# A change to a kernel

A Trainium2 kernel in raw Bass. Each change is traced through the code before it is run; then its result is given, and at the end why.

## The inputs

From the reference program:

~~~python
kernel_name = 'mk_adaln_d1_jaxref_r4_9b2dc8'
~~~

The reference program's inputs, by name, type and shape:

~~~text
L0_attn_x: float32 [4, 512, 512]
L0_attn_ln1_g: float32 [512]
L0_attn_ln1_b: float32 [512]
L0_attn_ln2_g: float32 [512]
L0_attn_ln2_b: float32 [512]
L0_attn_tm_decay: float32 [512]
L0_attn_tm_first: float32 [512]
L0_attn_tm_mk: float32 [1, 1, 512]
L0_attn_tm_mv: float32 [1, 1, 512]
L0_attn_tm_mr: float32 [1, 1, 512]
L0_attn_Wk: float32 [512, 512]
L0_attn_Wv: float32 [512, 512]
L0_attn_Wr: float32 [512, 512]
L0_attn_Wo: float32 [512, 512]
L0_attn_cm_mk: float32 [1, 1, 512]
L0_attn_cm_mr: float32 [1, 1, 512]
L0_attn_Wkey: float32 [2048, 512]
L0_attn_Wval: float32 [512, 2048]
L0_attn_Wcr: float32 [512, 512]
L0_ffn_Wsh_up: float32 [2, 512, 256]
L0_ffn_Wsh_down: float32 [2, 256, 512]
L0_ffn_Wrt_up: float32 [16, 512, 256]
L0_ffn_Wrt_down: float32 [16, 256, 512]
L0_ffn_W_router: float32 [512, 16]
L0_c: float32 [4, 512]
L0_wmod: float32 [512, 3072]
~~~

## The kernel

This version passes the check below. Parts that the changes do not touch are left out, as marked.

~~~python
from contextlib import ExitStack
import concourse.bass as bass
from concourse import mybir
F32 = mybir.dt.float32
F32R = mybir.dt.float32r
BF16 = mybir.dt.bfloat16
I32 = mybir.dt.int32
ALU = mybir.AluOpType
ACT = mybir.ActivationFunctionType
AX = mybir.AxisListType
P = 128
H = 512
KT = H // P
NB = 4
T = 512
TT = T // P
NT = NB * TT
F = 4 * H
MF = F // P
EPS = 1e-5
UNIT = KT * H
HALF = UNIT // 2
NE = 16
NS = NB * T * 2 // P + NE
FULL = NB * T * 2 // P
# ... lines 26 to 32 stand in the diff
NG = 8
NSILU = 4
# ... lines 35 to 38 left out
    def __init__(self, sem, step=1):
        self.sem, self.step, self.n = sem, step, 0
# ... lines 41 to 44 left out
def adaln_block(nc, x_d, c_d, wmod_d, vecs_d, wtm_d, wcm_d, wrt_d, wex_d, out_d):
    top = ExitStack()
    with top:
        def sem(name):
            return top.enter_context(nc.semaphore(name))
        def sbuf(stack, name, shape, dt=F32):
            return stack.enter_context(nc.sbuf_tensor(name, shape, dt))
# ... lines 52 to 67 left out
        gates = sbuf(top, "gates", [P, 2, NT])
        pos = sbuf(top, "pos", [P, 2, NT], I32)
        tab = sbuf(top, "tab", [1, 2, NSX], I32)
        tend = sbuf(top, "tend", [1, NE + 1], I32)
# ... lines 72 to 82 left out
        overlay = ExitStack()
# ... lines 84 to 87 left out
        overlay = ExitStack()
# ... lines 89 to 136 left out
        ps2 = ExitStack()
# ... lines 138 to 140 left out
        last_ps = psum(ps2, "last_ps", [P, 512])
        ph2.close()
# ... lines 143 to 153 stand in the diff
        overlay = ExitStack()
        sbuf(overlay, "ex_w_head6", [P, RING - 1, 2, UNIT], F32R)
        ht1 = sbuf(overlay, "ht1", [P, 2, KT, T], F32R)
        overlay.close()
        overlay = ExitStack()
        sbuf(overlay, "ex_w_head4", [P, BASE + 2, 2, UNIT], F32R)
        bsb = sbuf(overlay, "bsb", [P, NT - SB * TT, H])
        overlay.close()
        overlay = ExitStack()
# ... lines 163 to 174 stand in the diff
        tends = sbuf(ph3, "tends", [P, NE])
        begin = sbuf(ph3, "begin", [P, NE])
        edge = sbuf(ph3, "edge", [P, NE, NB])
        shift = sbuf(ph3, "shift", [P, NE * NB + 1])
        jump = sbuf(ph3, "jump", [P, NE * NB])
        picked = sbuf(ph3, "picked", [P, NE * NB])
        cols = sbuf(ph3, "cols", [P, 2])
        ecol = sbuf(ph3, "ecol", [P, 2])
        total = sbuf(ph3, "total", [1, 1])
# ... lines 184 to 209 left out
        ph4 = ExitStack()
        sbuf(ph4, "ex_w4", [P, RING, 2, UNIT], F32R)
        sbuf(ph4, "ht4", [P, 2, KT, T], F32R)
        sbuf(ph4, "x4m4", [P, 2, T])
        xsT = sbuf(ph4, "xsT", [P, 2, 2, KT, P], F32R)
        mbT = sbuf(ph4, "mbT", [P, 2, 2, 2, P], F32R)
# ... lines 216 to 222 stand in the diff
        xs_ps = [psum(ps4, f"xs_ps{i}", [P, KT, P]) for i in range(2)]
        up4_ps = [psum(ps4, f"up4_ps{i}", [P, 512]) for i in range(2)]
        tm_ps = psum(ps4, "tm_ps", [P, KT, P])
        dn4_ps = [psum(ps4, f"dn4_ps{i}", [P, 512]) for i in range(2)]
        ph4.close()
        ps4.close()
        ps5 = ExitStack()
# ... lines 230 to 235 left out
        s_wmod = [sem(f"s_wmod{i}") for i in range(6)]
# ... lines 237 to 241 left out
        s_whi = sem("s_whi")
        s_wlo = sem("s_wlo")
# ... lines 244 to 286 left out
        s_up = sem("s_up")
# ... lines 288 to 290 left out
        s_dn = sem("s_dn")
        s_gsh = sem("s_gsh")
        s_base = sem("s_base")
        s_gb = sem("s_gb")
# ... lines 295 to 300 stand in the diff
        s_col = sem("s_col")
        s_tabps = sem("s_tabps")
        s_tab = sem("s_tab")
        s_scat = [sem(f"s_scat{i}") for i in range(TT + 2)]
# ... lines 305 to 328 left out
        s_kk = sem("s_kk")
# ... lines 330 to 332 left out
        s_kv = sem("s_kv")
# ... lines 334 to 341 left out
        s_x4 = sem("s_x4")
# ... lines 343 to 375 left out
        w_of = {"K": wkv_w[:, 0], "V": wkv_w[:, 1], "R": wro_w[:, 0], "O": wro_w[:, 1], "S": wro_w[:, 2]}
        w_load_order = ["K", "V", "R", "O", "S"]
# ... lines 378 to 384 left out
        raw_order += [("S", NB - 1), ("X", NB - 1)]
        split_order = [r for r in raw_order if r[0] != "X"]
# ... lines 387 to 406 stand in the diff
            return before + 32 * (t // NG + 1)
        def ring_slot(e):
            return BASE + e % ERING
# ... lines 410 to 413 left out
        def dn_of(t):
            return dn_ps[t % 4] if t < SB * TT else dn5_ps[(t - SB * TT) % 6]
# ... lines 416 to 422 stand in the diff
            return [mm_count("K", NB - 1, 3), mm_count("V", NB - 1, 3), mm_count("R", NB - 1, 3),
                    mm_count("O", NB - 1, 3), mm_count("O", NB - 1, 3)] + 3 * [mm_count("S", NB - 1, 3)]
# ... lines 425 to 428 left out
        def wait_hT_free(eng, kind, b, k):
            i = turns.index((kind, b))
            if i:
                k0, b0 = turns[i - 1]
                eng.wait_ge(s_raw, split_count("R" if k0 == 1 else "S", b0, k))
# ... lines 434 to 462 left out
        def _(sp):
            sp.dma_start(cT[:, :, :], c_d).then_inc(s_small, 16)
            for i in (1, 0):
                sp.dma_start(wmod[:, i], wmod_d[i]).then_inc(s_wmod[i], 16)
# ... lines 467 to 481 left out
            def load_half(n, src):
                if n >= 2:
                    sp.wait_ge(s_whi, n - 1)
                    sp.wait_ge(s_wlo, n - 1)
                sp.dma_start(stage[:, n % 2], src).then_inc(s_stage[n % 2], 16)
# ... lines 487 to 493 left out
            for i in row_order[2:]:
                sp.dma_start(wmod[:, i], wmod_d[i]).then_inc(s_wmod[i], 16)
# ... lines 496 to 604 left out
            def load_x2(b, j):
                t = b * TT + j
                if b:
                    sp.wait_ge(s_x4, t - TT + 1)
# ... lines 609 to 619 left out
            def store_x4(t):
                sp.wait_ge(s_x4, t + 1)
# ... lines 622 to 626 left out
            def load_ht(b):
                for i in range(2):
                    sp.wait_ge(s_h5Tst[i], 32 * (b + 1))
                if b == 0:
                    sp.wait_ge(s_kk, (NB - 1) * MF + 12)
                elif b == 1:
                    sp.wait_ge(s_kvt, TT)
                elif b == 2:
                    sp.wait_ge(s_up, KT)
                else:
                    sp.wait_ge(s_dn, SB * TT)
                for k in range(KT):
                    sp.dma_start(ht_of(b)[:, 1, k].bitcast(F32), h5T_s[b, :, k, :]).then_inc(s_h5r[b % 2], 16)
            def load_gb(b):
                if b:
                    sp.wait_ge(s_gsh, b * TT)
# ... lines 643 to 657 stand in the diff
                    sp.wait_ge(s_scat[j], 32 * (b + 1))
            load_ga(0)
# ... lines 660 to 663 left out
            for b in range(1, NB):
# ... lines 665 to 672 left out
                store_h5T((b - 1) * TT + 3)
                load_base(b, [2, 3])
# ... lines 675 to 701 stand in the diff
            sp.wait_ge(s_tab, 1)
            def rows(a, q):
                return a.rearrange("(s p) h -> s p h", p=P)[bass.ds(q, 1)].rearrange("s p h -> (s p) h")
            def tile_of(q):
                return sp.value_load(tab[0:1, 1, bass.ds(q, 1)], min_val=0, max_val=NSX - 1)
            def load_xs(q, par, wait=None):
                tile = tile_of(q)
                if wait is not None:
                    sp.wait_ge(s_tx, wait)
                sp.dma_start(xsb[:, par], rows(xs_s, tile)).then_inc(s_xs[par], 16)
            def store_y(q, par, count):
                tile = tile_of(q)
                sp.wait_ge(s_y4, count)
                sp.dma_start(rows(ys_s, tile), ysb[:, par]).then_inc(s_yst[par], 16)
# ... lines 716 to 729 stand in the diff
            sp.wait_ge(s_yst[1], pairs * 16 + 16)
            sp.sem_inc(s_end, 1)
# ... lines 732 to 736 left out
        def _(pe):
            def modulation(i, bank):
                pe.wait_ge(s_wmod[i], 16)
# ... lines 740 to 742 left out
            def first_rows(i):
                pe.wait_ge(s_wmod[i], 16)
# ... lines 745 to 767 left out
            def channels_out(s, b, tiles=range(KT)):
                m_ = mix[:, mix_slot(s, b)]
                if b == 0:
                    n = 2 * (w_load_order.index(s) + 1)
                    pe.wait_ge(s_whi, n)
                    pe.wait_ge(s_wlo, n)
# ... lines 774 to 783 left out
            def tokens_out(s, b, tiles=range(TT)):
                if b == 0:
                    n = 2 * (w_load_order.index(s) + 1)
                    pe.wait_ge(s_whi, n)
                    pe.wait_ge(s_wlo, n)
# ... lines 789 to 845 left out
            def key(g):
# ... lines 847 to 854 left out
                if b == 0 and m % KT == 0:
                    pe.wait_ge(s_whi, 10 + 2 * (u + 1))
                    pe.wait_ge(s_wlo, 10 + 2 * (u + 1))
# ... lines 858 to 865 left out
                mm.then_inc(s_kk, 1)
            def value(g):
                b, m = divmod(g, MF)
                u = 2 * (m // KT) + 1
                if b == 0 and m % KT == 0:
                    pe.wait_ge(s_whi, 10 + 2 * (u + 1))
                    pe.wait_ge(s_wlo, 10 + 2 * (u + 1))
# ... lines 873 to 882 left out
                mm.then_inc(s_kv, 1)
            def last_values():
                pe.wait_ge(s_sihi, NB * MF)
                pe.wait_ge(s_silo, NB * MF)
                for j in range(TT):
                    for g in (NB * MF - 2, NB * MF - 1):
# ... lines 889 to 892 left out
                        if j == TT - 1 and m < MF - 1:
                            mm.then_inc(s_kv, 1)
# ... lines 895 to 907 left out
            def prefix_sums(b):
                pe.wait_ge(s_cho, b + 1)
                c = chosen[:, :, :].rearrange("p t e -> p (t e)")
                pe.matmul(pf_ps[:, 0], upper[:, :], c, start=True, stop=True)
                pe.matmul(pf_ps[:, 1].rearrange("p (e t) -> p e t", t=TT),
                          onesb[:, :].to_broadcast([P, P]), chosen[:, :, :].rearrange("p t e -> p e t"),
                          start=True, stop=True)\
                    .then_inc(s_pf, 1)
# ... lines 916 to 942 left out
            def shared_up(b, tiles=range(KT)):
                for m in tiles:
# ... lines 945 to 947 left out
                    else:
                        pe.wait_ge(s_silo, NB * MF)
                    if m == 0 and b == SB:
                        pe.wait_ge(s_txhi, pairs * 2 + 2)
                        pe.wait_ge(s_txlo, pairs * 2 + 2)
                    if n == 0:
                        pe.wait_ge(s_whi, 28)
                        pe.wait_ge(s_wlo, 28)
# ... lines 956 to 961 left out
                    mm.then_inc(s_up, 1)
            def shared_down(b, tiles, parts):
                if b == 0 and 0 in tiles:
                    pe.wait_ge(s_whi, 30)
                    pe.wait_ge(s_wlo, 30)
                for j in tiles:
                    t = b * TT + j
                    if 0 in parts:
                        if t == SB * TT:
                            pe.wait_ge(s_g4, pairs * 2 + 1)
                            pe.wait_ge(s_tmhi, pairs * 2 + 1)
                            pe.wait_ge(s_tmlo, pairs * 2 + 1)
                            pe.wait_ge(s_y4, pairs * 2 + 1 + AHEAD)
                        if t >= SB * TT:
                            if t >= SB * TT + 6:
                                pe.wait_ge(s_gsh, t - 5)
                        elif t >= 4:
                            pe.wait_ge(s_gsh, t - 3)
                        else:
                            pe.wait_ge(s_kvr, NT - TT + j + 1)
                    for k in parts:
                        if j == 0:
                            pe.wait_ge(s_midhi, b * KT + k + 1)
                            pe.wait_ge(s_midlo, b * KT + k + 1)
                        a = [mid_of(b)[:, i, k, j * P:(j + 1) * P] for i in range(2)]
                        w = [ex_w[:, 1, i, k * H:(k + 1) * H] for i in range(2)]
                        mm = mm3(pe, dn_of(t)[:, :], a, w, k == 0, k == KT - 1)
                    if KT - 1 in parts:
                        mm.then_inc(s_dn, 1)
# ... lines 991 to 995 left out
            last = NT - TT
            first, rest, every = range(KT - 1), [KT - 1], range(KT)
            shared_up(0, [0, 1])
            turn5(last)
            shared_up(0, [2])
            router(last)
            turn5(last + 1)
# ... lines 1003 to 1023 stand in the diff
                pe.wait_ge(s_xs[par], xs_count)
                if free_count is not None:
# ... lines 1026 to 1030 left out
            def expert_of(q):
                both = pe.value_load(tab[0:1, 0, bass.ds(q, 1)], min_val=0, max_val=8 * NE - 1)
# ... lines 1033 to 1065 left out
            first = expert_of(0)
# ... lines 1067 to 1069 left out
            pairs = pe.value_load(tend[0:1, NE:NE + 1], min_val=NE // 2, max_val=NS // 2)
# ... lines 1071 to 1090 left out
        def _(dve):
            own = Count(s_dve)
            def done(ins):
                dve.wait_ge(s_dve, own.up(ins))
            dve.memset(hT[:, :, 0:1], 0.0).then_inc(s_const, 1)
            dve.wait_ge(s_csil, 1)
            dve.tensor_tensor(cT[:, :, :], cT[:, :, :], sgc[:, :, :], ALU.mult).then_inc(s_csil, 1)
# ... lines 1098 to 1119 left out
            def first_norm_c(b):
# ... lines 1121 to 1125 left out
                for j in range(TT):
                    dve.scalar_tensor_tensor(out=xb[:, j], in0=xb[:, j], scalar=rs1[:, j:j + 1], in1=shift[:, :],
                                             op0=ALU.mult, op1=ALU.add).then_inc(s_h0, 1)
# ... lines 1129 to 1136 left out
            def centred(kind, b):
# ... lines 1138 to 1142 left out
                dve.scalar_tensor_tensor(out=nm[:, :].rearrange("p (t a) -> p t a", a=1), in0=mv[:, :, 0:1], scalar=-1.0,
                                         in1=rs[:, :].rearrange("p (t a) -> p t a", a=1),
                                         op0=ALU.mult, op1=ALU.mult).then_inc(s_out, 1)
# ... lines 1146 to 1150 left out
            def mixed(s, b, k):
# ... lines 1152 to 1164 left out
                dve.scalar_tensor_tensor(out=out, in0=dT[:, k, :], scalar=vecs[:, vec, k:k + 1],
                                         in1=hT[:, k, 0:T], op0=ALU.mult, op1=ALU.add).then_inc(s_out, 1)
            def mixed_lo(s, b, k):
                i = split_order.index((s, b))
                dve.wait_ge(s_mhi, split_count(s, b, k))
                dve.tensor_tensor(mix[:, i % 2, 1, k, :], raw_at(s, b, k), mix[:, i % 2, 0, k, :].bitcast(F32),
                                  ALU.subtract).then_inc(s_mlo, 1)
            def v_out(b, m):
# ... lines 1173 to 1175 left out
                dve.tensor_tensor(eT[:, m, :], mm_ps[m][:, :], eT[:, m, :], ALU.mult).then_inc(s_vm, 1)
            def wkv(b, m):
# ... lines 1178 to 1180 left out
                dve.tensor_tensor(eT[:, m, :], eT[:, m, :], rec[:, m % 2], ALU.mult).then_inc(s_va, 1)
            def r_out(b, m):
# ... lines 1183 to 1185 left out
                dve.tensor_tensor(eT[:, m, :], mm_ps[m][:, :], eT[:, m, :], ALU.mult).then_inc(s_rw, 1)
# ... lines 1187 to 1206 left out
            def gate_floor(i):
# ... lines 1208 to 1212 left out
                dve.scalar_tensor_tensor(out=src, in0=modt[:, 0], scalar=-1.0, in1=modt[:, 1],
                                         op0=ALU.add, op1=ALU.mult).then_inc(s_ke, 1)
# ... lines 1215 to 1220 left out
            dve.tensor_scalar(floor[:, :], vecs[:, V_FIRST, :], -1.0, PP0, ALU.mult, ALU.add).then_inc(s_ke, 1)
# ... lines 1222 to 1350 left out
            def silu_lo(g):
                dve.wait_ge(s_sihi, g + 1)
                dve.tensor_tensor(silu[:, g % NSILU, 1, :], kk_ps[g % 2][:, :], silu[:, g % NSILU, 0, :].bitcast(F32),
                                  ALU.subtract).then_inc(s_silo, 1)
            def post_a(t):
                if t < NT - TT:
                    dve.wait_ge(s_kv, (t // TT + 1) * MF)
# ... lines 1358 to 1360 left out
                dve.tensor_tensor(x4b[:, t % TT], kv_ps[t % TT][:, :], x4b[:, t % TT], ALU.mult).then_inc(s_kvr, 1)
            def post_b(t):
                dve.wait_ge(s_kvr, t + 1)
                dve.wait_ge(s_u, t + 1)
                dve.tensor_tensor(x4b[:, t % TT], x4b[:, t % TT], ub[:, t % TT], ALU.add).then_inc(s_x4, 1)
            def post_c(t):
                dve.wait_ge(s_x4, t + 1)
# ... lines 1368 to 1370 left out
                done(dve.bn_aggr(mv5[:, t % 2], st5[:, t % 2]))
                dve.tensor_scalar(mv5[:, t % 2, 1:2], mv5[:, t % 2, 1:2], EPS, None, ALU.add).then_inc(s_st5, 1)
# ... lines 1373 to 1382 stand in the diff
                dve.wait_ge(s_hcb, t + 1)
                dve.wait_ge(s_rs5, t + 1)
                dve.scalar_tensor_tensor(out=h5_row(t), in0=h5_row(t), scalar=rs5[:, t % 2:t % 2 + 1],
                                         in1=bc2[:, 2], op0=ALU.mult, op1=ALU.add).then_inc(s_h5, 1)
            def xk_lo(b, tiles):
                for k in tiles:
                    n = b * KT + k
                    dve.wait_ge(s_xkhi, n + 1)
                    dve.tensor_tensor(xk[:, 1, k, :], xk_in(b, k)[0], xk[:, 0, k, :].bitcast(F32), ALU.subtract)\
# ... lines 1392 to 1488 left out
            def ht_lo(b, tiles):
                if b == 1 and 0 in tiles:
                    dve.wait_ge(s_htlo, KT)
                hi, lo = (ht_of(b)[:, i] for i in range(2))
                for k in tiles:
                    dve.wait_ge(s_hthi, b * KT + k + 1)
                    dve.tensor_tensor(lo[:, k, :], lo[:, k, :].bitcast(F32), hi[:, k, :].bitcast(F32), ALU.subtract)\
                        .then_inc(s_htlo, 1)
            def mid_lo(n):
                b, m = divmod(n, KT)
                dve.wait_ge(s_midhi, n + 1)
                dve.tensor_tensor(mid_of(b)[:, 1, m, :], up_ps[n % 2][:, :], mid_of(b)[:, 0, m, :].bitcast(F32),
                                  ALU.subtract).then_inc(s_midlo, 1)
            def gb_shared(t):
                dve.wait_ge(s_dn, t + 1)
                dve.wait_ge(s_gb, 16 * (t // TT + 1))
                if t < TT:
                    dve.wait_ge(s_x4st[t], 16 * NB)
                if t == TT:
                    dve.wait_ge(s_rt, NT)
                    for i in range(2):
                        dve.wait_ge(s_h5Tst[i], 16 * NT // 2)
                dve.tensor_tensor(base8[:, t], dn_ps[t % 4][:, :], gb_bc[:, :], ALU.mult).then_inc(s_gsh, 1)
            def base_add(t):
                dve.wait_ge(s_gsh, t + 1)
                dve.wait_ge(s_x4l, 16 * SB * TT)
                dve.tensor_tensor(base8[:, t], base8[:, t], x4_of(t), ALU.add).then_inc(s_base, 1)
            def gates_a():
                own.up(dve.tensor_tensor(pr[:, :, 0:NE], rt_ps[:, :, :], per_token(gates[:, 0], NT), ALU.subtract))
                dve.tensor_tensor(pr[:, :, NE:NE + 1], gates[:, 1].rearrange("p (t a) -> p t a", a=1),
                                  gates[:, 0].rearrange("p (t a) -> p t a", a=1), ALU.subtract).then_inc(s_sub, 1)
                dve.wait_ge(s_dve, own.n)
            def gates_b():
# ... lines 1522 to 1529 stand in the diff
                done(dve.tensor_tensor(begin[:, :], tends[:, :], ntile[:, :, NB], ALU.subtract))
                own.up(dve.memset(shift[:, 0:1], 0.0))
                own.up(dve.tensor_tensor(edge[:, :, :], ntile[:, :, 0:NB],
                                         begin[:, :].rearrange("p (e a) -> p e a", a=1).to_broadcast([P, NE, NB]),
                                         ALU.add))
                done(dve.tensor_tensor(shift[:, 1:].rearrange("p (e b) -> p e b", b=NB), place[:, :, :],
                                       begin[:, :].rearrange("p (e a) -> p e a", a=1).to_broadcast([P, NE, NB]),
                                       ALU.subtract))
                done(dve.tensor_tensor(jump[:, :], shift[:, 1:], shift[:, 0:NE * NB], ALU.subtract))
                done(dve.scalar_tensor_tensor(out=picked[:, :], in0=edge[:, :, :].rearrange("p e b -> p (e b)"),
                                              scalar=pcol[:, :], in1=jump[:, :], op0=ALU.is_le, op1=ALU.mult))
                done(dve.tensor_reduce(cols[:, 1:2], picked[:, :], AX.X, ALU.add))
                done(dve.tensor_tensor(cols[:, 1:2], cols[:, 1:2], pcol[:, :], ALU.add))
            def table_b():
                done(dve.tensor_scalar(picked[:, 0:NE], tends[:, :], pcol[:, :], None, ALU.is_le))
                done(dve.tensor_reduce(ecol[:, 0:1], picked[:, 0:NE], AX.X, ALU.add))
                done(dve.tensor_scalar(ecol[:, 0:1], ecol[:, 0:1], float(NE - 1), None, ALU.min))
                done(dve.tensor_scalar(picked[:, 0:NE], thr[:, :], ecol[:, 0:1], None, ALU.is_le))
                done(dve.tensor_reduce(ecol[:, 1:2], picked[:, 0:NE], AX.X, ALU.add))
                done(dve.tensor_scalar(ecol[:, 0:1], ecol[:, 0:1], 9.0, float(BASE), ALU.mult, ALU.add))
                dve.scalar_tensor_tensor(out=cols[:, 0:1], in0=ecol[:, 1:2], scalar=float(-ERING), in1=ecol[:, 0:1],
                                         op0=ALU.mult, op1=ALU.add).then_inc(s_col, 1)
            def table_c():
                own.up(dve.tensor_copy(tend[:, 0:NE], tends[0:1, :]))
                done(dve.tensor_scalar(total[:, :], tends[0:1, NE - 1:NE], 0.5, -0.25, ALU.mult, ALU.add))
                done(dve.tensor_scalar(total[:, :], total[:, :], 8388608.0, None, ALU.add))
                done(dve.tensor_scalar(total[:, :], total[:, :], -8388608.0, None, ALU.add))
                done(dve.tensor_copy(tend[:, NE:NE + 1], total[:, :]))
# ... lines 1558 to 1576 left out
            post_d(t + 2)
            post_c(t + 3)
# ... lines 1579 to 1613 stand in the diff
                    .then_inc(s_txlo, 1)
            def turned_mid_lo(par, count):
                dve.wait_ge(s_tmhi, count)
                dve.tensor_tensor(mbT[:, par, 1], tm_ps[:, 0:2, :], mbT[:, par, 0].bitcast(F32), ALU.subtract)\
                    .then_inc(s_tmlo, 1)
            def y_out(par, count, stored):
                dve.wait_ge(s_d4, count)
                if stored is not None:
# ... lines 1622 to 1625 left out
            dve.sem_inc(s_yst[0], 16)
            turned_lo(0, 1)
# ... lines 1628 to 1643 stand in the diff
                    dve.wait_ge(s_dn, t + 1)
                    ins = dve.tensor_tensor(g1b[:, t], dn_of(t)[:, :], g1b[:, t], ALU.add)
                    ins.then_inc(s_gsh, 1)
            def combine_b(t):
                b = t // TT
                if t >= SB * TT:
                    dve.wait_ge(s_gsh, t + 1)
                dve.wait_ge(s_bsl, 16 * (NT - SB * TT + NB))
# ... lines 1652 to 1674 left out
        @block.scalar
        def _(act):
# ... lines 1677 to 1691 stand in the diff
                k0 = (n % 2) * KT // 2
                act.activation(w[:, 0, k0:k0 + KT // 2, :], stage[:, n % 2].rearrange("p (k c) -> p k c", c=H),
                               ACT.Copy).then_inc(s_whi, 1)
# ... lines 1695 to 1740 left out
            def rw_hi(b, m):
# ... lines 1742 to 1747 left out
                act.activation(rw[:, 0, m, :], eT[:, m, :], ACT.Copy).then_inc(s_rwhi, 1)
# ... lines 1749 to 1872 left out
            def xk_hi(b, tiles=range(KT)):
                for k in tiles:
# ... lines 1875 to 1877 left out
                    if b:
                        act.wait_ge(s_kk, b * MF)
                    act.activation(xk[:, 0, k, :], src, ACT.Copy).then_inc(s_xkhi, 1)
            def silu_hi(g):
                act.wait_ge(s_kk, g + 1)
                act.activation(kk_ps[g % 2][:, :], kk_ps[g % 2][:, :], ACT.Silu).then_inc(s_silu, 1)
                act.wait_ge(s_silu, g + 1)
                if g >= NSILU:
                    act.wait_ge(s_kv, g - NSILU + 1)
                act.activation(silu[:, g % NSILU, 0, :], kk_ps[g % 2][:, :], ACT.Copy).then_inc(s_sihi, 1)
            def to_h5T(t):
# ... lines 1889 to 1894 left out
                act.activation(h5T_of(t), t5_ps[:, :, :], ACT.Copy).then_inc(s_h5T, 1)
            def ht_hi(b, tiles=range(KT)):
                act.wait_ge(s_h5r[b % 2], 64 * (b // 2 + 1))
                if b == NB - 1:
                    act.wait_ge(s_end, 2)
                for k in tiles:
                    act.activation(ht_of(b)[:, 0, k, :], ht_of(b)[:, 1, k, :].bitcast(F32), ACT.Copy)\
                        .then_inc(s_hthi, 1)
# ... lines 1903 to 1905 left out
            for g in range(NB * MF):
                b, m = divmod(g, MF)
                if m == MF - 1 and b + 1 < NB:
                    xk_hi(b + 1, [0, 1])
                silu_hi(g)
                if 14 + g < 26:
                    weight_hi(14 + g)
                if b and m in (4, 5):
                    to_h5T((b - 1) * TT + 2 * (m - 4))
# ... lines 1915 to 1932 stand in the diff
                    act.wait_ge(s_up, n + 1)
                    act.activation(up_ps[n % 2][:, :], up_ps[n % 2][:, :], ACT.Gelu).then_inc(s_gelu, 1)
                    act.wait_ge(s_gelu, n + 1)
                    if b == 0 and m == 0:
                        act.wait_ge(s_kk, NB * MF)
                    if b == 1 and m == 0:
                        act.wait_ge(s_kvt, TT)
                    if 2 <= b < SB:
# ... lines 1941 to 1964 stand in the diff
            def gelu4(par, count):
                act.wait_ge(s_u4, count)
                act.activation(mb[:, par], up4_ps[par][:, 0:H // 2], ACT.Gelu).then_inc(s_g4, 1)
            def turned_mid_hi(par, count):
                act.wait_ge(s_tm, count)
                act.activation(mbT[:, par, 0], tm_ps[:, 0:2, :], ACT.Copy).then_inc(s_tmhi, 1)
# ... lines 1971 to 1975 left out
            pairs = act.value_load(tend[0:1, NE:NE + 1], min_val=NE // 2, max_val=NS // 2)
            with act.Fori(0, pairs) as i:
# ... lines 1978 to 1980 left out
                gelu4(0, i * 2 + 3)
# ... lines 1982 to 1987 stand in the diff
            gelu(2, [0, 1])
            ht_hi(3, [0, 1])
            gelu(2, [2])
            ht_hi(3, [2, 3])
            scaled([0])
            gelu(2, [3])
            scaled([1, 2, 3, 4])
            gelu(3, [0])
# ... lines 1996 to 2003 left out
        def _(pool):
# ... lines 2005 to 2012 left out
            pool.iota(iot[:, :], [[ERING, NE]], base=ERING, channel_multiplier=0).then_inc(s_con, 1)
# ... lines 2014 to 2025 left out
            pool.memset(ones16[:, :], 1.0).then_inc(s_con, 1)
# ... lines 2027 to 2038 stand in the diff
                                   w[:, 0, k0:k0 + KT // 2, :].bitcast(F32), ALU.subtract).then_inc(s_wlo, 1)
# ... lines 2040 to 2061 left out
            def base_of(t):
# ... lines 2063 to 2065 left out
                pool.tensor_tensor(x4b[:, j], x4b[:, j], bc2[:, 0], ALU.mult).then_inc(s_w, 1)
                pool.tensor_tensor(ub[:, j], ub[:, j], bc2[:, 0], ALU.mult).then_inc(s_gx2, 1)
                pool.wait_ge(s_gx2, t + 1)
                pool.tensor_tensor(ub[:, j], ub[:, j], h5b[:, t % 2], ALU.add).then_inc(s_u, 1)
            def scatters(b):
                pool.wait_ge(s_pos, b + 1)
                if b == 0:
                    pool.wait_ge(s_zero, 16 * (2 * NSX - FULL) // 4)
                for t in range(b * TT, (b + 1) * TT):
                    for c in range(2):
                        pool.indirect_dma_start(xs_s, bass.IndirectOffsetOnAxis(ap=pos[:, c, t:t + 1], axis=0),
                                                h5_row(t), None).then_inc(s_scat[t % TT], 16)
            def post_rsqrt(t):
                pool.wait_ge(s_st5, t + 1)
                if t >= 2:
                    pool.wait_ge(s_h5, t - 1)
                pool.tensor_tensor(rs5[:, t % 2:t % 2 + 1], mv5[:, t % 2, 1:2], neghalf[:, :], ALU.pow)\
                    .then_inc(s_rs5, 1)
# ... lines 2084 to 2103 left out
            def ht_lo(b, tiles=range(KT)):
                for k in tiles:
                    n = b * KT + k
# ... lines 2107 to 2129 stand in the diff
            def expert_done(e):
                end = pool.value_load(tend[0:1, e:e + 1], min_val=1, max_val=NS)
                pool.wait_ge(s_d4, end)
            def expert_split(n):
                e = PRE + n // 2
                pool.wait_ge(s_exs[n % 2], 16 * (n // 2 + 1))
# ... lines 2136 to 2145 stand in the diff
                hi, lo = (ex_w[:, ring_slot(e), i, half] for i in range(2))
                pool.tensor_tensor(hi, stage[:, n % 2], zero[:, 0:1].to_broadcast([P, HALF]), ALU.add).then_inc(s_exd, 1)
                pool.wait_ge(s_exd, 2 * n + 1)
                pool.tensor_tensor(lo, stage[:, n % 2], hi.bitcast(F32), ALU.subtract).then_inc(s_exd, 1)
                if n % 2:
# ... lines 2151 to 2167 stand in the diff
            pool.tensor_tensor(thr[:, 0:1], zero[:, 0:1], zero[:, 1:2], ALU.add)
            for t in range(SB * TT, NT):
                pool.dma_start(bsb[:, t - SB * TT], x4_s[t]).then_inc(s_bsl, 16)
            pool.wait_ge(s_end, 2)
            pool.wait_ge(s_bsl, 16 * (NT - SB * TT + NB))
# ... lines 2173 to 2178 stand in the diff
                        .then_inc(s_gat[t % NG], 16)
def kernel(**inputs):
# ... lines 2181 to 2213 left out
~~~

## The check

Each version is built for the chip and then run in the instruction-level simulator with its race detector on. The run must end, and the outputs must be finite and agree with the reference within bounds. A version can fail by a data race, a semaphore race, a deadlock, NaN or inf, wrong values, a read of memory that it has not written, or a refusal by the build. The simulator fills memory that was never written with NaN and refuses most reads of bytes that still belong to an earlier tile. The race detector takes semaphore waits and drains, with what follows from them, as order. Queue order serves between TensorE's matmuls and transposes, except in the row-tile case below; on another engine it does not order a compute instruction's write after an earlier compute instruction's read, whatever the distance. It also counts as data races, when nothing orders them, two engines on one PSUM bank and 32-partition quadrant, reads included; two matmuls from different row tiles of one tiling mode into one bank and quadrant; and two Pool instructions in which different Q7 cores both read or both write the same 16 partitions, the cores being counted from each operand's start partition. A wait on an engine's compute instruction covers its earlier compute instructions. Most reads of SBUF or PSUM bytes last written under another tensor's name are refused, padding included.

## Change 1, to the kernel above

~~~diff
--- before.py
+++ after.py
@@ -26,7 +26,8 @@
 NSX = NS + 4
 RING = 7
 BASE = 2
-PRE = 3
+PRE = 4
+PEEL = 7
 AHEAD = 2
 SB = 2
 ERING = RING - BASE
@@ -143,11 +144,6 @@
         ps2.close()
         ph3 = ExitStack()
         overlay = ExitStack()
-        sbuf(overlay, "ex_w_head5", [P, RING - 2, 2, UNIT], F32R)
-        h5l = sbuf(overlay, "h5l", [P, TT, H])
-        x4h = sbuf(overlay, "x4h", [P, TT, H])
-        overlay.close()
-        overlay = ExitStack()
         sbuf(overlay, "ex_w_head5g", [P, RING - 2, 2, UNIT], F32R)
         g1b = sbuf(overlay, "g1b", [P, NT, H])
         overlay.close()
@@ -163,12 +159,14 @@
         sbuf(overlay, "ex_w_head2", [P, BASE, 2, UNIT], F32R)
         g2b = sbuf(overlay, "g2b", [P, NT, H])
         overlay.close()
+        overlay = ExitStack()
+        ex_raw = sbuf(overlay, "ex_raw", [P, BASE + PRE, 2, UNIT])
+        overlay.close()
         ex_w = sbuf(ph3, "ex_w", [P, RING, 2, UNIT], F32R)
         ht = sbuf(ph3, "ht", [P, 2, KT, T], F32R)
         x4m = sbuf(ph3, "x4m", [P, 2, H])
         mid = sbuf(ph3, "mid", [P, 2, 2, KT, T], F32R)
-        sbuf(ph3, "xsb3", [P, 2, H])
-        x4n = sbuf(ph3, "x4n", [P, 2, H])
+        sbuf(ph3, "ub3", [P, TT, H])
         gb_bc = sbuf(ph3, "gb_bc", [P, H])
         pr = sbuf(ph3, "pr", [P, NT, NE + 1])
         tops = sbuf(ph3, "tops", [P, NT])
@@ -216,7 +214,7 @@
         mb = sbuf(ph4, "mb", [P, 2, H // 2])
         sbuf(ph4, "mid0_rest", [P, H])
         ysb = sbuf(ph4, "ysb", [P, 2, H])
-        sbuf(ph4, "mid1_rest", [P, 6, H])
+        x4r = sbuf(ph4, "x4r", [P, 6, H])
         xsb = sbuf(ph4, "xsb", [P, 2, H])
         gb2 = sbuf(ph4, "gb2", [P, NB, H])
         ps4 = ExitStack()
@@ -295,6 +293,7 @@
         s_x4l = sem("s_x4l")
         s_sub = sem("s_sub")
         s_exp = sem("s_exp")
+        s_gates = sem("s_gates")
         s_cho = sem("s_cho")
         s_pf = sem("s_pf")
         s_pos = sem("s_pos")
@@ -387,20 +386,19 @@
         def cm_half(n):
             n -= 10
             return wcm_d[n // 2, :, (n % 2) * HALF:(n % 2 + 1) * HALF]
-        def ex_half(n):
-            n -= 26
-            return wex_d[n // 2, :, (n % 2) * HALF:(n % 2 + 1) * HALF]
+        def ex_part(n, i, rows=None):
+            u, k0 = (n - 26) // 2, (n % 2) * KT // 2
+            rows = ex_w if rows is None else rows
+            return rows[:, u, i].rearrange("p (k c) -> p k c", c=H)[:, k0:k0 + KT // 2, :]
         def h5_row(t):
             j = t % TT
-            if t >= NT - TT:
-                return h5l[:, j]
             return stage[:, j // 2, (j % 2) * H:(j % 2 + 1) * H]
         def h5T_of(t):
             if t >= NT - 2:
                 return h5b[:, t % 2].rearrange("p (k c) -> p k c", c=P)
             return h5T[:, t % 2]
         def x4_of(t):
-            return x4h[:, t] if t < TT else x4m[:, t - TT] if t < TT + 2 else x4n[:, t - TT - 2]
+            return x4m[:, t] if t < 2 else x4r[:, t - 2]
         def gathered(t):
             i = t % NG
             before = 32 * NB if i < TT else 0 if i < TT + 2 else 16 * (NE - PRE)
@@ -416,7 +414,7 @@
         def ex_free():
             last = (NB - 1) * MF
             return [(s_kk, last + 4), (s_kv, last + 4), (s_kk, last + 8), (s_kv, last + 8),
-                    (s_kv, last + 12)]
+                    (s_kv, last + 12), (s_kk, last + 16)]
         def cm_unit(u):
             return cm_w[:, UNIT_SLOT[u]]
         def cm_free():
@@ -643,15 +641,16 @@
                 else:
                     sp.wait_ge(s_u, NT)
                 sp.dma_start(gb_bc[:, :], mod_s[5, b:b + 1, :].partition_broadcast(P)).then_inc(s_gb, 16)
+            def load_unit(u):
+                sp.wait_ge(*ex_free()[u])
+                sp.dma_start(ex_raw[:, u, 1], wex_d[u]).then_inc(s_wmod[u], 16)
             def load_x4(tiles):
                 for t in tiles:
                     sp.wait_ge(s_x4st[t % TT], 16 * (t // TT + 1))
                     if t == 0:
-                        sp.wait_ge(s_kk, NB * MF)
-                    if t == TT:
                         sp.wait_ge(s_xklo, NB * KT)
-                    if t == TT + 2:
-                        sp.wait_ge(s_x4, NT)
+                    if t == 2:
+                        sp.wait_ge(s_dn, SB * TT)
                     sp.dma_start(x4_of(t), x4_s[t]).then_inc(s_x4l, 16)
             def scatters_landed(b):
                 for j in range(TT):
@@ -675,27 +674,23 @@
                 if b + 1 < NB:
                     load_xk(b + 1)
             load_gb(0)
-            scatters_landed(NB - 2)
-            load_half(26, ex_half(26))
-            load_half(27, ex_half(27))
+            for u in range(4):
+                load_unit(u)
             load_ht(0)
-            for n in range(28, 34):
-                load_half(n, ex_half(n))
-            load_ht(1)
+            load_unit(4)
+            load_unit(5)
             last = NT - TT
             store_x4(last)
+            load_ht(1)
             store_x4(last + 1)
             store_h5T(last)
-            load_x4(range(TT))
+            load_x4(range(2))
             store_h5T(last + 1)
             store_x4(last + 2)
             load_ht(2)
             store_x4(last + 3)
             store_h5T(last + 2)
             store_h5T(last + 3)
-            load_x4(range(TT, SB * TT))
-            load_half(34, ex_half(34))
-            load_half(35, ex_half(35))
             load_gb(1)
             scatters_landed(NB - 1)
             sp.wait_ge(s_zero, 16 * (2 * NSX - FULL) // 4)
@@ -716,14 +711,19 @@
             load_xs(0, 0)
             load_xs(1, 1)
             load_xs(2, 0, 1)
-            load_xs(3, 1, 2)
-            load_ht(NB - 1)
-            pairs = sp.value_load(tend[0:1, NE:NE + 1], min_val=NE // 2, max_val=NS // 2)
-            with sp.Fori(0, pairs) as i:
+            load_x4(range(2, SB * TT))
+            def pair(i):
                 load_xs(i * 2 + 4, 0, i * 2 + 3)
                 store_y(i * 2, 0, i * 2 + 1 + AHEAD)
                 load_xs(i * 2 + 5, 1, i * 2 + 4)
                 store_y(i * 2 + 1, 1, i * 2 + 2 + AHEAD)
+            for i in range(PEEL):
+                pair(i)
+            sp.wait_ge(s_base, SB * TT)
+            load_ht(NB - 1)
+            pairs = sp.value_load(tend[0:1, NE:NE + 1], min_val=NE // 2, max_val=NS // 2)
+            with sp.Fori(PEEL, pairs) as i:
+                pair(i)
             store_y(pairs * 2, 0, pairs * 2 + 1 + AHEAD)
             sp.wait_ge(s_yst[0], pairs * 16 + 32)
             sp.sem_inc(s_end, 1)
@@ -1003,21 +1003,21 @@
             shared_up(0, [3])
             router(last + 1)
             turn5(last + 2)
-            shared_down(0, [0], every)
+            shared_down(0, [0], [0, 1])
             router(last + 2)
             turn5(last + 3)
-            shared_down(0, [1], [0, 1])
+            shared_down(0, [0], [2, 3])
             router(last + 3)
-            shared_down(0, [1], [2, 3])
-            shared_down(0, [2], every)
+            shared_down(0, [1], every)
+            shared_down(0, [2], [0, 1])
+            prefix_sums(NB - 1)
+            shared_down(0, [2], [2, 3])
             shared_down(0, [3], every)
-            prefix_sums(NB - 1)
             shared_up(1)
-            shared_down(1, [0, 1], first)
-            shared_down(1, [0, 1], rest)
-            shared_down(1, [2], every)
+            shared_down(1, [0], first)
             table_row()
-            shared_down(1, [3], every)
+            shared_down(1, [0], rest)
+            shared_down(1, [1, 2, 3], every)
             pe.wait_ge(s_tab, 1)
             pe.wait_ge(s_gsh, SB * TT)
             def turn_x(q, par, xs_count, free_count):
@@ -1373,10 +1373,8 @@
                 dve.wait_ge(s_cs, 32 * (t // TT + 1))
                 if t < TT:
                     dve.wait_ge(s_wlo, 26)
-                elif t < NT - TT:
+                else:
                     dve.wait_ge(s_scat[t % TT], 32 * (t // TT))
-                elif t == NT - TT:
-                    dve.wait_ge(s_kk, NB * MF)
                 dve.scalar_tensor_tensor(out=h5_row(t), in0=x4b[:, t % TT], scalar=mv5[:, t % 2, 0:1],
                                          in1=bc2[:, 1], op0=ALU.subtract, op1=ALU.mult).then_inc(s_hcb, 1)
             def post_d(t):
@@ -1522,8 +1520,8 @@
                 dve.wait_ge(s_exp, 1)
                 done(dve.tensor_reduce(tops[:, :], pr[:, :, 0:NE], AX.X, ALU.add))
                 done(dve.reciprocal(gates[:, 0], tops[:, :]))
-                done(dve.tensor_tensor(gates[:, 1].rearrange("p (t a) -> p t a", a=1), pr[:, :, NE:NE + 1],
-                                       gates[:, 0].rearrange("p (t a) -> p t a", a=1), ALU.mult))
+                dve.tensor_tensor(gates[:, 1].rearrange("p (t a) -> p t a", a=1), pr[:, :, NE:NE + 1],
+                                  gates[:, 0].rearrange("p (t a) -> p t a", a=1), ALU.mult).then_inc(s_gates, 1)
             def table_a():
                 done(dve.tensor_tensor_scan(tends[:, :], ones16[:, :].to_broadcast([P, NE]), ntile[:, :, NB], 0.0,
                                             ALU.mult, ALU.add))
@@ -1579,35 +1577,27 @@
             mid_lo(2)
             post_d(t + 3)
             mid_lo(3)
-            ht_lo(1, range(KT))
+            ht_lo(1, [0, 1])
             route(NB - 1)
+            gb_shared(0)
+            ht_lo(1, [2])
             place_a(NB - 1)
             place_b(NB - 1)
+            ht_lo(1, [3])
+            gates_a()
+            table_a()
+            table_b()
+            table_c()
+            gb_shared(1)
             mid_lo(4)
-            gb_shared(0)
+            gb_shared(2)
             mid_lo(5)
-            gb_shared(1)
-            gb_shared(2)
+            gb_shared(3)
             mid_lo(6)
-            gb_shared(3)
-            table_a()
             mid_lo(7)
-            table_b()
-            ht_lo(2, range(KT))
-            table_c()
-            gb_shared(4)
-            gates_a()
-            gb_shared(5)
             table_d()
-            base_add(0)
-            gb_shared(6)
-            base_add(1)
-            base_add(2)
-            base_add(3)
-            gb_shared(7)
             for t in range(TT, SB * TT):
-                base_add(t)
-            gates_b()
+                gb_shared(t)
             def turned_lo(par, count):
                 dve.wait_ge(s_txhi, count)
                 dve.tensor_tensor(xsT[:, par, 1], xs_ps[par][:, :, :], xsT[:, par, 0].bitcast(F32), ALU.subtract)\
@@ -1628,16 +1618,31 @@
             turned_lo(1, 2)
             turned_mid_lo(0, 1)
             pairs = dve.value_load(tend[0:1, NE:NE + 1], min_val=NE // 2, max_val=NS // 2)
-            with dve.Fori(0, pairs) as i:
+            def pair(i):
                 turned_lo(0, i * 2 + 3)
                 y_out(0, i * 2 + 1, i * 16 + 16)
                 turned_mid_lo(1, i * 2 + 2)
                 turned_lo(1, i * 2 + 4)
                 y_out(1, i * 2 + 2, i * 16 + 16)
                 turned_mid_lo(0, i * 2 + 3)
+            def beside(i):
+                if i < 2:
+                    ht_lo(2, [2 * i, 2 * i + 1])
+                elif i < 6:
+                    base_add(2 * i - 4)
+                    base_add(2 * i - 3)
+                else:
+                    gates_b()
+            for i in range(PEEL):
+                pair(i)
+                beside(i)
+            with dve.Fori(PEEL, pairs) as i:
+                pair(i)
             y_out(0, pairs * 2 + 1, pairs * 16 + 16)
             def combine_a(t):
                 dve.wait_ge(s_o1, t + 1)
+                if t == 0:
+                    dve.wait_ge(s_gates, 1)
                 done(dve.scalar_tensor_tensor(out=g1b[:, t], in0=g2b[:, t], scalar=gates[:, 1, t:t + 1],
                                               in1=g1b[:, t], op0=ALU.mult, op1=ALU.add))
                 if t >= SB * TT:
@@ -1677,15 +1682,15 @@
             act.wait_ge(s_small, 16)
             act.activation(sgc[:, :, :], cT[:, :, :], ACT.Sigmoid).then_inc(s_csil, 1)
             def weight_hi(n):
+                if n >= 26:
+                    act.wait_ge(s_wmod[(n - 26) // 2], 32)
+                    act.activation(ex_part(n, 0), ex_part(n, 1, ex_raw), ACT.Copy).then_inc(s_whi, 1)
+                    return
                 act.wait_ge(s_stage[n % 2], 16 * (n // 2 + 1))
                 if 4 <= n < 10:
                     act.wait_ge(s_modps, max(rows_summed(i) for i in (n // 2 * 2 - 4, n // 2 * 2 - 3)))
                 if n < 10:
                     w = w_of[w_load_order[n // 2]]
-                elif n >= 26:
-                    u = (n - 26) // 2
-                    w = ex_w[:, u].rearrange("p i (k c) -> p i k c", c=H)
-                    act.wait_ge(*ex_free()[u])
                 else:
                     w = cm_unit((n - 10) // 2)
                     act.wait_ge(s_mm, cm_free()[(n - 10) // 2])
@@ -1915,18 +1920,14 @@
                     to_h5T((b - 1) * TT + 2 * (m - 4) + 1)
                 if m == MF - 1 and b + 1 < NB:
                     xk_hi(b + 1, [2, 3])
-                if b == NB - 1 and m == 11:
-                    weight_hi(26)
-                    weight_hi(27)
-                if b == NB - 1 and m == 12:
-                    ht_hi(0, [0, 1])
+                if b == NB - 1 and m in (9, 10, 11, 12):
+                    weight_hi(26 + 2 * (m - 9))
+                    weight_hi(27 + 2 * (m - 9))
                 if b == NB - 1 and m == 13:
-                    ht_hi(0, [2, 3])
-                    weight_hi(28)
-                if b == NB - 1 and m == 14:
-                    weight_hi(29)
+                    ht_hi(0)
                 if b == NB - 1 and m == 15:
-                    weight_hi(30)
+                    weight_hi(34)
+                    weight_hi(35)
             def gelu(b, tiles=range(KT)):
                 for m in tiles:
                     n = b * KT + m
@@ -1941,24 +1942,22 @@
                         act.wait_ge(s_dn, (b - 1) * TT)
                     act.activation(mid_of(b)[:, 0, m, :], up_ps[n % 2][:, :], ACT.Copy).then_inc(s_midhi, 1)
             last = NT - TT
-            weight_hi(31)
             gelu(0, [0])
-            weight_hi(32)
+            weight_hi(36)
             gelu(0, [1])
-            weight_hi(33)
             to_h5T(last)
-            ht_hi(1)
+            weight_hi(37)
             gelu(0, [2])
             to_h5T(last + 1)
             gelu(0, [3])
             to_h5T(last + 2)
+            ht_hi(1, [0, 1])
             to_h5T(last + 3)
+            ht_hi(1, [2, 3])
             ht_hi(2)
-            weight_hi(34)
-            weight_hi(35)
-            gelu(1)
             act.wait_ge(s_sub, 1)
             act.activation(pr[:, :, :], pr[:, :, :], ACT.Exp).then_inc(s_exp, 1)
+            gelu(1)
             def turned_hi(par, count):
                 act.wait_ge(s_tx, count)
                 act.activation(xsT[:, par, 0], xs_ps[par][:, :, :], ACT.Copy).then_inc(s_txhi, 1)
@@ -1982,6 +1981,7 @@
                 turned_hi(1, i * 2 + 4)
                 turned_mid_hi(0, i * 2 + 3)
             def scaled(tiles):
+                act.wait_ge(s_gates, 1)
                 for t in tiles:
                     act.wait_ge(s_gat[t % NG], gathered(t))
                     act.activation(g1b[:, t], g1b[:, t], ACT.Copy, scale=gates[:, 0, t:t + 1]).then_inc(s_o1, 1)
@@ -2027,12 +2027,12 @@
             pool.memset(neghalf[:, :], -0.5).then_inc(s_id, 1)
             pool.wait_ge(s_id, 2)
             def weight_lo(n):
-                if n < 10:
-                    w = w_of[w_load_order[n // 2]]
-                elif n < 26:
-                    w = cm_unit((n - 10) // 2)
-                else:
-                    w = ex_w[:, (n - 26) // 2].rearrange("p i (k c) -> p i k c", c=H)
+                if n >= 26:
+                    pool.wait_ge(s_whi, n + 1)
+                    pool.tensor_tensor(ex_part(n, 1), ex_part(n, 1, ex_raw), ex_part(n, 0).bitcast(F32),
+                                       ALU.subtract).then_inc(s_wlo, 1)
+                    return
+                w = w_of[w_load_order[n // 2]] if n < 10 else cm_unit((n - 10) // 2)
                 k0 = (n % 2) * KT // 2
                 pool.wait_ge(s_whi, n + 1)
                 pool.tensor_tensor(w[:, 1, k0:k0 + KT // 2, :], stage[:, n % 2].rearrange("p (k c) -> p k c", c=H),
@@ -2107,23 +2107,22 @@
                     pool.wait_ge(s_hthi, n + 1)
                     pool.tensor_tensor(ht[:, 1, k, :], ht[:, 1, k, :].bitcast(F32), ht[:, 0, k, :].bitcast(F32),
                                        ALU.subtract).then_inc(s_htlo, 1)
-            weight_lo(26)
-            weight_lo(27)
+            for n in range(26, 34):
+                weight_lo(n)
             ht_lo(0)
-            weight_lo(28)
-            weight_lo(29)
-            weight_lo(30)
-            post_rsqrt(NT - 4)
-            weight_lo(31)
-            for t in range(NT - 3, NT):
-                post_rsqrt(t)
-            weight_lo(32)
-            weight_lo(33)
             weight_lo(34)
             weight_lo(35)
+            for t in range(NT - TT, NT):
+                post_rsqrt(t)
+            scatters(NB - 1)
+            weight_lo(36)
+            weight_lo(37)
             def expert_load(n):
                 if n >= 2:
                     pool.wait_ge(s_exd, 2 * (n - 1))
+                elif n == 0:
+                    for i in range(TT):
+                        pool.wait_ge(s_scat[i], 32 * NB)
                 e = PRE + n // 2
                 pool.dma_start(stage[:, n % 2], wex_d[2 + e, :, (n % 2) * HALF:(n % 2 + 1) * HALF])\
                     .then_inc(s_exs[n % 2], 16)
@@ -2136,10 +2135,6 @@
                 if n % 2 == 0:
                     if ring_slot(e) == RING - 1 and e < ERING:
                         pool.wait_ge(s_up, SB * KT)
-                    if ring_slot(e) == RING - 2 and e < ERING:
-                        pool.wait_ge(s_base, TT)
-                        for i in range(TT):
-                            pool.wait_ge(s_scat[i], 32 * NB)
                     if e >= ERING:
                         expert_done(e - ERING)
                 half = slice((n % 2) * HALF, (n % 2 + 1) * HALF)
@@ -2151,17 +2146,17 @@
                     pool.wait_ge(s_exd, 2 * n + 2)
                     pool.sem_inc(s_exr, 8)
             halves = 2 * (NE - PRE)
-            pool.wait_ge(s_wlo, 36)
+            pool.wait_ge(s_wlo, 38)
             expert_load(0)
             expert_load(1)
-            scatters(NB - 1)
             pool.sem_inc(s_exr, 8 * PRE)
             pool.wait_ge(s_tab, 1)
             for n in range(halves):
                 expert_split(n)
                 if n + 2 < halves:
                     expert_load(n + 2)
-                if n == 4:
+                if n == 16:
+                    pool.wait_ge(s_gates, 1)
                     for b in range(NB):
                         pool.dma_start(gb2[:, b], mod_s[5, b:b + 1, :].partition_broadcast(P)).then_inc(s_bsl, 16)
             expert_done(NE - ERING + 1)
@@ -2173,6 +2168,8 @@
             for t in range(NT):
                 if t >= NG:
                     pool.wait_ge(s_o1, t - NG + 1)
+                if t == NG:
+                    pool.wait_ge(s_up, (NB - 1) * KT + 1)
                 for c, buf in ((0, g1b[:, t]), (1, g2b[:, t])):
                     pool.indirect_dma_start(buf, None, ys_s,
                                             bass.IndirectOffsetOnAxis(ap=pos[:, c, t:t + 1], axis=0))\
~~~

### Trace

1. Hunks in order.
 - Constants: PRE 3→4, PEEL=7.
 - ph3/ph4 buffers: h5l and x4h go; ex_raw overlays units 0..5 of ex_w; x4n/xsb3 become ub3; mid1_rest becomes x4r.
 - New semaphore s_gates.
 - ex_part replaces ex_half; h5_row always uses stage; x4_of uses x4m and x4r; ex_free gains a sixth entry.
 - SP: load_unit on s_wmod[u]; reordered load_ht and load_x4; the xs/y section gets `pair`, seven peeled trips and a later load_ht(3), and loses one line before its loop.
 - PE: order of shared_down, prefix_sums, table_row.
 - DVE: post_c wait; gates_b signal; new order; peeled pairs with `beside`; s_gates wait in combine_a.
 - ACT: weight_hi from ex_raw, new order, Exp before gelu(1), s_gates in scaled.
 - Pool: weight_lo in place, scatters(3) earlier, stage wait in expert_load, gb2 at n == 16, s_up wait at t == NG.

2. Unit counts. BASE+PRE = 6 units give halves 26..37. The Pool wait `pool.wait_ge(s_wlo, 38)` equals the last half plus one. PE's waits of 28 (unit 0) and 30 (unit 1) keep their meaning. s_exr starts at 8*4 = 32 and grows by 8 for each of 12 experts, to 128. gathered() uses 16*(16-4) = 192, and 24 halves over two s_exs semaphores give 12*16 = 192. The counts agree.

3. Names over ex_raw. Does a reader find bytes under a wrong name? DMA writes ex_raw[:, u, 1]; ACT reads `ex_part(n, 1, ex_raw)` and writes ex_w[:, u, 0]; Pool reads the ex_raw half and writes the same half as ex_w[:, u, 1] after s_whi n+1. Half n touches only its own k0 range, so the other half stays ex_raw until its turn. PE reads ex_w only after s_whi/s_wlo. This closes. s_wmod[u] goes 16→32; PE's wait at 16 precedes the s_kk/s_kv counts that load_unit waits on, so the increments are ordered.

4. Unit 5 (80 to 96 KiB of ex_w) formerly held h5l and x4h, whose writers waited for s_kk 64. The new entry `(s_kk, last + 16)` is 48+16 = 64, the same point. Slot 5 is now preloaded as expert 3, so dropping the RING-2 wait leaves only e = 8 there, under expert_done(3). Slot 6 (e = 4) still waits for s_up 8, after ht1's last read.

5. stage as h5 rows of block 3. post_c waits for s_scat 32*3 = 96, so block 2's rows have been read by the scatters. expert_load(0) waits s_scat[i] ≥ 128 for four i before it overwrites stage. Could a PE transpose still read those rows? scatters(3) waits s_pos 4, which follows route(3), the routers and the transposes feeding them. It closes.

6. Does Pool's earlier scatters(3) stop weight_lo(36) and with it PE? scatters(3) needs place_b(3), which needs prefix_sums(3) after shared_down(0, [2], [0, 1]). That uses units 0 and 1 only, finished by weight_lo(26..29). DVE reaches route(3) through ht_lo(1, [0, 1]), fed by ACT's ht_hi(1) after to_h5T(last + 2). No cycle is visible.

7. x4r. mid1's region is 16 KiB: ysb 4 KiB plus x4r 12 KiB. load_x4 waits `s_dn, SB * TT` = 8 at t == 2, so shared_down(1) has read mid. x4m tiles 0 and 1 wait on s_xklo 16 as the old x4m load did. base_add waits s_x4l 16*8 = 128, reached once SP issues load_x4(range(2, 8)), before its pairs. load_ht(3) waits s_base 8, and DVE runs its base_adds in `beside(2..5)`, before pair 6. No cycle here.

8. gates_b and gb2. gb2 (8 KiB) lies over the second half of ub3, gb_bc, pr and tops. Pool waits s_gates 1 before the gb2 loads, and s_gates comes from the last instruction of gates_b, which follows the readers of those bytes on DVE. It closes.

9. SP's token tile loads. Which tiles are loaded? The new text is
`load_xs(0, 0)`, `load_xs(1, 1)`, `load_xs(2, 0, 1)`, then `load_x4(...)`, then `pair(i)` with `load_xs(i * 2 + 4, 0, i * 2 + 3)` and `load_xs(i * 2 + 5, 1, i * 2 + 4)`.
Trip 0 loads tiles 4 and 5, trip 1 tiles 6 and 7, trip 6 tiles 16 and 17. The removed line `load_xs(3, 1, 2)` has no replacement. Could tile 3 be loaded elsewhere? Every load in the printed section has been listed; none has q = 3.

10. Consequence, with numbers. Tile q takes parity q % 2 and raises s_tx to q+1, as the waits show: load_xs(2, 0, 1) waits for tile 0 turned, and DVE's turned_lo(1, i * 2 + 4) handles tile 2i+3. s_xs[1] receives 16 from tile 1, then 32 only from the next parity-1 load. That is now tile 5, issued after `sp.wait_ge(s_tx, 4)`, that is, after tile 3 has been turned. PE turns tile 3 after `pe.wait_ge(s_xs[par], xs_count)`. The call with its xs_count is left out, but a second use of xsb[:, 1] has to wait for the second DMA's full 16, so 32, since only the full increment shows that the data landed (the Trainium skill's DMA page).

11. Test for an escape. SP in trip 0: load_xs(4, 0, 3) passes when tile 2 is turned, store_y(0) passes when y tile 0 is ready, then load_xs(5, 1, 4) waits for s_tx 4. PE stands at tile 3 waiting for s_xs[1] 32 with the value at 16. SP issues in order and the load that gives 32 sits behind its own wait. DVE's turned_lo(1, 4) and ACT's turned_hi(1, 4) wait on the same turn. Nothing printed raises s_xs[1] otherwise. If xs_count were 16, stale rows would be used instead, but the passing loop would then have read unlanded data.

12. Remaining places. combine_a and scaled wait s_gates. `t == NG` waits s_up 13. pairs ≥ 8 exceeds PEEL = 7, so Fori(7, pairs) is well formed.

13. Forecast: the resource moves close, but the missing tile-3 load leaves SP waiting for s_tx 4 and PE waiting for s_xs[1] 32, each on the other, on every schedule. The run should hang in the first pair of the expert phase. A race met earlier in left-out code is only possible.

Verdict before the run: it deadlocks (chance of passing: 3 in 100).

### Result

The version deadlocked.

~~~text
DeadlockException: Deadlock detected!
simulate(): machine quiescent with 10 timeline(s) still parked — deadlock:
  Core 0: SP waits for PE, PE waits for SP.
  The program has branches, so an instruction said to be still to come may never run.
  Core 0: SP is stuck at I-10012 (FusedRegOps, just before kernel.py:706): s_tx (Sem202) is 3 and must be >= 4. PE I-5185 (Matmult, kernel.py:1029) adds 1 on each pass of its loop, and PE is stuck in that loop at I-5326; 1 more instruction would add to it.
  Core 0: PE is stuck at I-5326 (EventSemaphore, just before kernel.py:1029): s_xs1 (Sem201) is 16 and must be >= 32. SP I-738 (DMACopy, kernel.py:706) would add 16, but comes 1 instruction after I-10012, where SP is stuck; 7 more instructions would add to it.
  Core 0: DVE is stuck at I-7540 (TensorTensor, kernel.py:1603): s_txhi (Sem203) is 3 and must be >= 4. ACT I-9089 (Activation, kernel.py:1963) adds 1 on each pass of its loop, and ACT is stuck in that loop at I-9097; 1 more instruction would add to it.
  Core 0: PL is stuck at I-9605 (TensorTensor, kernel.py:2142): s_d4 (Sem210) is 1 and must be >= 2. PE I-5235 (Matmult, kernel.py:374) adds 1
~~~

## Trying a fix

Steps 9 to 11 found it: SP waits for s_tx 4 with s_tx at 3, while PE waits for s_xs1 32 with it at 16. The repair must supply the parity-1 load of tile 3; `load_xs(3, 1, 2)` must precede the wait in `pair(0)`.

~~~diff
--- before.py
+++ after.py
@@ -712,4 +712,5 @@
             load_xs(1, 1)
             load_xs(2, 0, 1)
+            load_xs(3, 1, 2)
             load_x4(range(2, SB * TT))
             def pair(i):
~~~

Tile 3 is fetched once s_tx reaches 2, when tile 1 has left xsb[:, 1]. Its increment takes s_xs[1] to 32, so PE can turn tile 3 and SP passes s_tx 4; later parity counts return to the earlier scheme. The line adds no space. The main risk is a second fault that the hang hid in the peeled pairs, in the later load_ht(NB - 1), or in the reuse of ex_w under g1b, whose owners partly stand in left-out lines. Chance of passing: 80 in 100.

The patched version passed the check.

The run confirms the whole version, the peeled pairs and later load_ht(NB - 1) included; the patched version was not run on a chip. The patch cures the fault: tile 3's rows are fetched. The line stands where it did before the change, its wait for `s_tx` 2 guards the reuse of `xsb[:, 1]`, and the rest of the change stays. The printed loads show no other missing tile.

## Why change 1 failed

The deciding rule comes from the code: a wait cannot be met by an increment queued behind a wait on its own result. Before the change, SP issued `load_xs(3, 1, 2)` in the prologue, ahead of the wait for tile 3's turn in its loop. A chip would hang as well, since these are ordinary semaphore waits on in-order instruction streams; not run.

The trace in hindsight. The trace's forecast was right. Step 9 decided it by listing every printed tile load and finding none for tile 3; steps 10 and 11 gave the values that the message prints. Step 10 inferred the count that PE waits for, because the `turn_x` call is left out; the message confirms it.

Step 6 is incomplete: its finding, "No cycle is visible", rests on left-out lines for the routers; the run got past that point, and the patched version keeps that order. The patched version also keeps the resource moves of steps 3 to 8 and passed with them. One detail of step 4 is false: e = 8 is not the only later expert in slot 5. With ERING = 5, e = 13 lands there too, and `expert_done(e - ERING)` guards it as expert_done(8), so dropping the wait stays safe. The list in step 8 is too short: by the printed sizes `gb2` also covers `tends`, `begin`, `edge`, `shift` and most of `jump`, which DVE reads in `table_a`, `table_b` and `table_c`, also before `gates_b`, so the `s_gates` wait covers those reads too. The trace forecast no second fault, and none showed.

To carry over. When a change rewrites a prologue and peels a loop that prefetches by tile index, list every index loaded by prologue and first trips, and check that each tile's load is issued before the loader waits on that tile's consumer.
